# A change to a kernel

A Trainium2 kernel in Tile for eight cores. Each change is traced through the code before it is run; then its result is given, and at the end why.

## The inputs

From the reference program:

~~~python
kernel_name = 'mk_recurrent_d1_jaxref_r4_ec451e'
_drawn_inputs = setup_float32
def setup_float32(seed: int=0):
    np.random.seed(seed)
    _w = jnp.asarray
    def _L0_attn_setup():
        import jax, jax.numpy as jnp
        import numpy as np
        B, S, D = (4, 512, 256)
        key = jax.random.key(0)
        kx, kq, kk, kv = jax.random.split(key, 4)
        bound = float(np.sqrt(6.0 / (D + D)))
        return {'x': jax.random.normal(kx, (B, S, D), dtype=jnp.float32), 'WQ': jax.random.uniform(kq, (D, D), jnp.float32, -bound, bound), 'WK': jax.random.uniform(kk, (D, D), jnp.float32, -bound, bound), 'WV': jax.random.uniform(kv, (D, D), jnp.float32, -bound, bound)}
    _L0_attn_in = _L0_attn_setup()
    def _L0_ffn_setup():
        import jax, jax.numpy as jnp
        import numpy as np
        E = 8
        G = 4
        LG = 2
        TOPK = 2
        ROUTE_SCALE = 1.0
        def _grouped_mm(x, w, counts):
            counts = counts.astype(jnp.int32)
            if hasattr(jax.lax, 'ragged_dot'):
                return jax.lax.ragged_dot(x, w, counts)
            offs = jnp.cumsum(counts)
            eid = jnp.searchsorted(offs, jnp.arange(x.shape[0]), side='right')
            oh = jax.nn.one_hot(eid, w.shape[0], dtype=x.dtype)
            return jnp.einsum('nd,ne,edh->nh', x, oh, w)
        key = jax.random.key(0)
        ks = jax.random.split(key, 8)
        bs, slen, dim, hid, shid = (2, 512, 256, 128, 256)
        std = 0.02
        return {'x': jax.random.normal(ks[0], (bs, slen, dim), jnp.float32), 'w_gate': jax.random.normal(ks[1], (E, dim), jnp.float32) * std, 'w1': jax.random.normal(ks[2], (E, dim, hid), jnp.float32) * std, 'w2': jax.random.normal(ks[3], (E, hid, dim), jnp.float32) * std, 'w3': jax.random.normal(ks[4], (E, dim, hid), jnp.float32) * std, 'sw1': jax.random.normal(ks[5], (shid, dim), jnp.float32) * std, 'sw2': jax.random.normal(ks[6], (dim, shid), jnp.float32) * std, 'sw3': jax.random.normal(ks[7], (shid, dim), jnp.float32) * std, 'expert_bias': jnp.zeros((E,), jnp.float32)}
    _L0_ffn_in = _L0_ffn_setup()
    _d = {'L0_attn_x': _L0_attn_in['x'], 'L0_attn_WQ': _L0_attn_in['WQ'], 'L0_attn_WK': _L0_attn_in['WK'], 'L0_attn_WV': _L0_attn_in['WV'], 'L0_ffn_w_gate': _L0_ffn_in['w_gate'], 'L0_ffn_w1': _L0_ffn_in['w1'], 'L0_ffn_w2': _L0_ffn_in['w2'], 'L0_ffn_w3': _L0_ffn_in['w3'], 'L0_ffn_sw1': _L0_ffn_in['sw1'], 'L0_ffn_sw2': _L0_ffn_in['sw2'], 'L0_ffn_sw3': _L0_ffn_in['sw3'], 'L0_ffn_expert_bias': _L0_ffn_in['expert_bias']}
    _x0 = _d['L0_attn_x']
    _d['L0_attn_x'] = jax.random.normal(jax.random.fold_in(jax.random.key(0), 1), (8, 512, 256), dtype=_x0.dtype)
    del _x0
    return _d
def setup_float32(seed=0):
    import zlib
    import numpy as np
    out = dict(_drawn_inputs(seed))
    spreads = {'L0_ffn_expert_bias': (0.0, 0.8)}
    factors = {'L0_attn_WQ': 8.0,
     'L0_attn_WK': 8.0,
     'L0_attn_WV': 8.0,
     'L0_ffn_w_gate': 8.0,
     'L0_ffn_w1': 8.0,
     'L0_ffn_w2': 8.0,
     'L0_ffn_w3': 8.0,
     'L0_ffn_sw1': 8.0,
     'L0_ffn_sw2': 8.0,
     'L0_ffn_sw3': 8.0}
    for name, (base, spread) in spreads.items():
        noise = np.random.default_rng([zlib.crc32(name.encode()), seed]).standard_normal(out[name].shape)
        drawn = base * np.exp(spread * noise) if base else spread * noise
        out[name] = jnp.asarray(drawn.astype(out[name].dtype))
    for name, factor in factors.items():
        out[name] = (out[name] * factor).astype(out[name].dtype)
    return out
def setup_inputs():
    return {k: jnp.asarray(v).astype(jnp.bfloat16) for k, v in setup_float32(0).items()}
~~~

## The kernel

This version passes the check below.

~~~python
from contextlib import ExitStack
from concourse import bass, mybir
from concourse.libnrt import (
    PhysicalAddress,
    get_dma_mask_from_physical,
    logical_to_physical_core_id,
)
from concourse.masks import make_causal_mask, make_identity
BF = mybir.dt.bfloat16
F32 = mybir.dt.float32
AF = mybir.ActivationFunctionType
OP = mybir.AluOpType
AX = mybir.AxisListType
ET = mybir.EngineType
GROUPS = [list(range(8))]
BIG = 1e30
PADV = -3e38
def input_shard_spec():
    every = ("core_a", "core_b", "hbm")
    return {
        "L0_attn_x": (every, None, None),
        "L0_ffn_sw1": (every, None),
        "L0_ffn_sw2": (every, None),
        "L0_ffn_sw3": (every, None),
        "L0_ffn_w1": (every, None, None),
        "L0_ffn_w3": (every, None, None),
    }
def view(ap, off, dims):
    return bass.AP(ap.tensor, ap.offset + off, [list(ap.ap[0])] + [list(d) for d in dims])
def kernel(tc, ins, outs):
    nc = tc.nc
    x = ins["L0_attn_x"]
    out = outs[0]
    dma, act, dve, pe, pool = nc.sync, nc.scalar, nc.vector, nc.tensor, nc.gpsimd
    with ExitStack() as es:
        sb = es.enter_context(tc.sbuf_pool(name="sb", bufs=1))
        mm = es.enter_context(tc.psum_pool(name="mm", bufs=8))
        es.enter_context(tc.manual_schedule(engines={ET.PE, ET.Activation, ET.DVE, ET.Pool}))
        def T(name, shape, dt=BF):
            return sb.tile(shape, dt, name=name)
        def pmm():
            return mm.tile([128, 512], F32, name="mm_t")
        def ptp():
            return pmm()[:].bitcast(BF)[:, 0:512]
        xt = [T(f"xt{i}", [128, 2, 256]) for i in range(2)]
        xr = x[0].rearrange("(h t p) d -> h p t d", h=2, p=128)
        WQ, WK, WV = (T(n, [128, 2, 256]) for n in ("WQ", "WK", "WV"))
        sw = T("sw", [96, 256])
        w13 = T("w13", [128, 2, 2, 128])
        w2 = T("w2", [128, 8, 256])
        wg = T("wg", [8, 256])
        bias = T("bias", [128, 8])
        def wload(eng, t, key):
            eng.dma_start(out=t[:], in_=ins[key].rearrange("(k p) n -> p k n", p=128))
        dma.dma_start(out=xt[0][:], in_=xr[0])
        pool.dma_start(out=wg[:], in_=ins["L0_ffn_w_gate"][:, :])
        act.dma_start(out=xt[1][:], in_=xr[1])
        wload(dma, WQ, "L0_attn_WQ")
        wload(dma, WK, "L0_attn_WK")
        for i, key in enumerate(("L0_ffn_sw1", "L0_ffn_sw3", "L0_ffn_sw2")):
            dma.dma_start(out=sw[32 * i:32 * i + 32, :], in_=ins[key][:, :])
        wload(dma, WV, "L0_attn_WV")
        for i, key in enumerate(("L0_ffn_w1", "L0_ffn_w3")):
            dma.dma_start(out=w13[:, :, i, :], in_=ins[key][0].rearrange("(p k) h -> p k h", k=2))
        act.preload_act_table_set("natural_log_exp_and_others")
        def expert_loads():
            dve.memset(w2[0:1, 0, 0:1], 0.0)
            dma.dma_start(out=w2[:], in_=ins["L0_ffn_w2"].rearrange("g h d -> h g d"))
        def xtile(t):
            return xt[t // 2][:, t % 2, :]
        ones = T("ones", [128, 512])
        dve.memset(ones[:], 1.0)
        ident = T("ident", [128, 128])
        make_identity(nc, ident[:])
        eps = T("eps", [128, 1], F32)
        pool.memset(eps[:], 1e-5)
        pool.dma_start(out=bias[:], in_=ins["L0_ffn_expert_bias"][:].partition_broadcast(128))
        warm = pmm()
        def spin(n, cols=512):
            for _ in range(n):
                pe.matmul(warm[:, 0:cols], lhsT=ones[:, 0:128], rhs=ones[:, 0:cols], start=True, stop=True)
        spin(5)
        gp = T("gp", [128, 4, 22], F32)
        dve.memset(gp[:], PADV)
        Lg = T("Lg", [128, 4, 4, 7])
        dve.memset(Lg[:], -1.5)
        eidx = T("eidx", [128, 8], F32)
        geb = T("geb", [128, 8, 9])
        dve.memset(geb[:], 1.0)
        sel8 = T("sel8", [64, 8])
        zero64 = T("zero64", [64, 8], F32)
        dve.memset(zero64[:], 0.0)
        Z = T("Z", [128, 2, 120])
        dve.memset(Z[:], 0.0)
        with nc.allow_low_precision("0/1 selection"):
            dve.tensor_reduce(out=sel8[:], in_=ident[0:64, 0:64].rearrange("p (r e) -> p e r", e=8), axis=AX.X, op=OP.add)
        TRI = T("TRI", [64, 8], F32)
        dve.tensor_tensor_scan(out=TRI[:], data0=sel8[:], data1=zero64[:], initial=0.0, op0=OP.add, op1=OP.add)
        a8 = T("a8", [8, 8, 256])
        recv = T("recv", [64, 1], F32)
        swall = T("swall", [128, 8, 192])
        AB = T("AB", [64, 256])
        Rall = T("Rall", [128, 9, 16])
        pool.memset(Rall[:], 0.0)
        ev = [T(f"ev{q}", [128, 8, 256]) for q in range(4)]
        cc = es.enter_context(
            tc.collective(replica_groups=GROUPS, shared_outs=[a8[:], recv[:], Rall[:], swall[:], AB[:]] + [e[:] for e in ev], sems=11)
        )
        pos = T("pos", [128, 8], F32)
        soff = T("soff", [8, 8], F32)
        cmask = T("cmask", [128, 128])
        bcon = T("bcon", [128, 3, 4], F32)
        def pool_constants():
            pool.iota(eidx[:], pattern=[[1, 8]], base=0, channel_multiplier=0, allow_small_or_imprecise_dtypes=True)
            pool.iota(pos[:], pattern=[[256, 4], [1, 2]], base=0, channel_multiplier=2, allow_small_or_imprecise_dtypes=True)
            pool.iota(soff[:], pattern=[[-128, 8]], base=0, channel_multiplier=0, allow_small_or_imprecise_dtypes=True)
            pool.affine_select(out=soff[:], in_=soff[:], compare_op=OP.is_equal, fill=0.0, base=0, pattern=[[0, 8]],
                               channel_multiplier=1)
            make_causal_mask(nc, cmask[:], mask_val=-BIG)
            pool.tensor_copy(bcon[:, 1:3, :], view(bias[:], 0, [[1, 2], [2, 4]]))
            pool.tensor_tensor(out=bcon[:, 0, :], in0=bcon[:, 1, :], in1=bcon[:, 2, :], op=OP.add)
        def k2(ap):
            return ap.rearrange("p (k s) -> p k s", k=2)
        def bc8(ap4):
            return ap4.unsqueeze(2).to_broadcast([128, 4, 8])
        ps = {}
        def copy(eng, d, src):
            (eng.copy if eng is act else eng.tensor_copy)(d, src)
        def evict_half(d, key, m, eng):
            copy(eng, d[:, m, :], k2(ps[key])[:, m, :])
        def evict(d, key, eng):
            copy(eng, d[:], k2(ps[key]))
        st = T("st", [128, 4, 6], F32)
        mv = T("mv", [128, 4, 2], F32)
        vep = T("vep", [128, 4], F32)
        rstd = T("rstd", [128, 4], F32)
        xn = [T(f"xn{t}", [128, 256]) for t in range(4)]
        sq = T("sq", [128, 256])
        def stats(tiles):
            for t in tiles:
                dve.bn_stats(out=st[:, t, :], in_=xtile(t))
            for t in tiles:
                dve.bn_aggr(out=mv[:, t, :], in_=st[:, t, :])
        def stats_act(t, step):
            if step == 0:
                act.activation(out=sq[:], in_=xtile(t), func=AF.Copy, scale=1.0 / 256, accum_out=mv[:, t, 0:1])
            if step == 1:
                act.activation(out=sq[:], in_=xtile(t), func=AF.Square, scale=-1.0, bias=mv[:, t, 0:1], accum_out=mv[:, t, 1:2])
        def inv_std(h):
            s = slice(2 * h, 2 * h + 2)
            if h == 1:
                act.activation(out=vep[:, 2:3], in_=mv[:, 2, 1:2], func=AF.Ln, bias=eps[:])
                act.activation(out=vep[:, 3:4], in_=mv[:, 3, 1:2], func=AF.Ln, bias=eps[:], scale=1.0 / 256)
            else:
                act.activation(out=vep[:, s], in_=mv[:, s, 1], func=AF.Ln, bias=eps[:])
            act.activation(out=rstd[:, s], in_=vep[:, s], func=AF.Exp, scale=-0.5)
        def norm(t, eng):
            eng.tensor_scalar(out=xn[t][:], in0=xtile(t), scalar1=mv[:, t, 0:1], scalar2=rstd[:, t:t + 1],
                              op0=OP.subtract, op1=OP.mult)
        xnT = [T(f"xnT{h}", [128, 2, 256]) for h in range(2)]
        WT = [T(f"WT{i}", [128, 2, 256]) for i in range(2)]
        swm = T("swm", [128, 192])
        wgs = T("wgs", [128, 2, 8])
        def trans4(key, src):
            p = ps[key] = ptp()
            for a in range(2):
                for k in range(2):
                    o = k * 256 + a * 128
                    pe.transpose(p[:, o:o + 128], src[a][:, k * 128:(k + 1) * 128], ident[:])
        def xntrans(h):
            trans4(f"xnT{h}", [xn[2 * h][:], xn[2 * h + 1][:]])
        def swtrans():
            p = ps["sw"] = ptp()
            for k in range(2):
                pe.transpose(p[:, k * 96:(k + 1) * 96], sw[:, k * 128:(k + 1) * 128], ident[0:96, 0:96])
        def send_shared():
            inc = cc.remote_dma_broadcast_einops(swall[:], swm[:], remote_sem=cc.sems[7], repeat="R p f -> S p R f")
            cc.wait_inc(cc.sems[7], inc, acquire=[swall[:]])
        def wtrans(key, w):
            trans4(key, [w[:, 0, :], w[:, 1, :]])
        def wgtrans():
            p = ps["wg"] = ptp()
            for k in range(2):
                pe.transpose(p[:, k * 8:k * 8 + 8], wg[:, k * 128:(k + 1) * 128], ident[0:8, 0:8])
        def gate_weights():
            dve.tensor_copy(wgs[:], ps["wg"][:, 0:16].rearrange("p (k e) -> p k e", k=2))
        def logits(h):
            if "lg" not in ps:
                ps["lg"] = pmm()[:, 0:32]
            for t in range(2):
                o = (2 * h + t) * 8
                for k in range(2):
                    pe.matmul(ps["lg"][:, o:o + 8], lhsT=xnT[h][:, k, t * 128:(t + 1) * 128], rhs=wgs[:, k, :],
                              start=(k == 0), stop=(k == 1))
        M = T("M", [128, 2, 256])
        def qkmat():
            p = ps["M"] = pmm()
            for a in range(2):
                for n in range(2):
                    pe.matmul(p[:, a * 256:(a + 1) * 256], lhsT=WT[0][:, n, a * 128:(a + 1) * 128], rhs=WT[1][:, n, :],
                              start=(n == 0), stop=(n == 1))
        TT = [T(f"TT{h}", [128, 2, 256]) for h in range(2)]
        V = [T(f"V{h}", [128, 2, 256]) for h in range(2)]
        hT = [T(f"hT{t}", [128, 2, 128]) for t in range(4)]
        s1 = [T(f"s1{t}", [128, 2, 128]) for t in range(4)]
        def proj(key, W, h):
            p = ps[key] = pmm()[:]
            for m in range(2):
                for k in range(2):
                    pe.matmul(p[:, m * 256:(m + 1) * 256], lhsT=W(k, m), rhs=xnT[h][:, k, :],
                              start=(k == 0), stop=(k == 1))
        def queries(h):
            proj(f"TT{h}", lambda k, m: M[:, k, m * 128:(m + 1) * 128], h)
        def hidden(h, i):
            proj(f"p{i}{h}", lambda k, m: view(swall[:], 768 * m + 2 * i + k, [[6, 128]]), h)
        def values(h):
            p = ps[f"V{h}"] = pmm()[:]
            for t in range(2):
                for k in range(2):
                    pe.matmul(p[:, t * 256:(t + 1) * 256], lhsT=xnT[h][:, k, t * 128:(t + 1) * 128], rhs=WV[:, k, :],
                              start=(k == 0), stop=(k == 1))
        def part(key, t):
            return k2(ps[f"{key}{t // 2}"])[:, :, (t % 2) * 128:(t % 2 + 1) * 128]
        def hidden_silu(t):
            act.activation(out=s1[t][:], in_=part("p0", t), func=AF.Silu)
        def hidden_mult(t):
            dve.tensor_tensor(out=hT[t][:], in0=s1[t][:], in1=part("p1", t), op=OP.mult)
        P = [T(f"P{t}", [128, 512]) for t in range(4)]
        PT = [T(f"PT{t}", [128, 512]) for t in range(4)]
        nmx = T("nmx", [128, 4], F32)
        rsum = T("rsum", [128, 4], F32)
        def scores(t):
            p = ps[f"s{t}"] = pmm()
            h = t // 2
            for j in range(h + 1):
                n = 256 if j < h else (t % 2 + 1) * 128
                for m in range(2):
                    pe.matmul(p[:, j * 256:j * 256 + n], lhsT=TT[h][:, m, (t % 2) * 128:(t % 2 + 1) * 128],
                              rhs=xnT[j][:, m, 0:n], start=(m == 0), stop=(m == 1 and j < h))
            pe.matmul(p[:, t * 128:(t + 1) * 128], lhsT=ident[:], rhs=cmask[:], start=False, stop=True)
        def smax(t):
            dve.tensor_reduce(out=nmx[:, t:t + 1], in_=ps[f"s{t}"][:, 0:(t + 1) * 128], axis=AX.X, op=OP.max, negate=True)
        def sexp(t):
            n = (t + 1) * 128
            act.activation(out=P[t][:, 0:n], in_=ps[f"s{t}"][:, 0:n], func=AF.Exp, bias=nmx[:, t:t + 1],
                           accum_out=rsum[:, t:t + 1])
        def ptrans(t):
            p = ps[f"pt{t}"] = ptp()
            for j in range(t + 1):
                pe.transpose(p[:, j * 128:(j + 1) * 128], P[t][:, j * 128:(j + 1) * 128], ident[:])
        def ptcopy(t, eng):
            n = (t + 1) * 128
            (eng.copy if eng is act else eng.tensor_copy)(PT[t][:, 0:n], ps[f"pt{t}"][:, 0:n])
        mx = T("mx", [128, 4], F32)
        d2 = T("d2", [128, 4, 8], F32)
        exx = T("exx", [128, 4, 3, 4], F32)
        smx = T("smx", [128, 4], F32)
        rcs = T("rcs", [128, 4], F32)
        bs = T("bs", [128, 4, 12], F32)
        sc = T("sc", [128, 4, 8], F32)
        rg = T("rg", [128, 4, 4], F32)
        mp = T("mp", [128, 4, 8], F32)
        m8 = T("m8", [128, 4, 8], F32)
        i8 = T("i8", [128, 4, 8], mybir.dt.uint16)
        E = T("E", [128, 4, 2, 8])
        gpa = gp[:]
        def gate(step, eng=dve):
            if step == "mx":
                eng.tensor_reduce(out=mx[:], in_=ps["lg"].rearrange("p (t e) -> p t e", t=4), axis=AX.X, op=OP.max)
            if step == "d2":
                eng.tensor_tensor(out=d2[:], in0=ps["lg"].rearrange("p (t e) -> p t e", t=4), in1=bc8(mx[:]), op=OP.subtract)
            if step == "ex":
                act.activation(out=view(exx[:], 4, [[12, 4], [1, 4], [4, 2]]), in_=view(d2[:], 0, [[8, 4], [2, 4], [1, 2]]),
                               func=AF.Exp)
            if step == "gpe":
                eng.tensor_tensor(out=exx[:, :, 0, :], in0=exx[:, :, 1, :], in1=exx[:, :, 2, :], op=OP.add)
            if step == "sum":
                eng.tensor_reduce(out=smx[:], in_=exx[:, :, 1:3, :], axis=AX.XY, op=OP.add)
            if step == "bs":
                eng.tensor_tensor(out=bs[:], in0=view(bcon[:], 0, [[0, 4], [1, 12]]), in1=smx[:].unsqueeze(2).to_broadcast([128, 4, 12]),
                                  op=OP.mult)
            if step == "ss":
                eng.tensor_tensor(out=view(gp[:], 3, [[22, 4], [7, 3], [1, 4]]), in0=exx[:],
                                  in1=bs[:].rearrange("p t (b g) -> p t b g", b=3), op=OP.add)
            if step == "rc":
                eng.reciprocal(rcs[:], smx[:])
            if step == "sc":
                eng.tensor_tensor(out=view(sc[:], 0, [[8, 4], [1, 2], [2, 4]]), in0=exx[:, :, 1:3, :],
                                  in1=view(rcs[:], 0, [[1, 4], [0, 2], [0, 4]]), op=OP.mult)
            if step == "Lg":
                eng.tensor_tensor(out=Lg[:, :, :, 0:3], in0=view(gpa, 0, [[22, 4], [1, 4], [1, 3]]),
                                  in1=view(gpa, 3, [[22, 4], [1, 4], [0, 3]]), op=OP.is_ge)
                eng.tensor_tensor(out=Lg[:, :, :, 3:6], in0=view(gpa, 4, [[22, 4], [1, 4], [1, 3]]),
                                  in1=view(gpa, 3, [[22, 4], [1, 4], [0, 3]]), op=OP.is_gt)
            if step == "rg":
                eng.tensor_reduce(out=rg[:], in_=Lg[:], axis=AX.X, op=OP.add)
            if step == "mp":
                for e in range(2):
                    dve.scalar_tensor_tensor(out=view(mp[:], e, [[8, 4], [2, 4]]), in0=rg[:], scalar=-BIG,
                                             in1=view(gpa, 10 + 7 * e, [[22, 4], [1, 4]]), op0=OP.mult, op1=OP.min)
            if step == "top":
                for t in range(4):
                    dve.max(out=m8[:, t, :], in_=mp[:, t, :])
            if step == "ix":
                for t in range(4):
                    dve.max_index(out=i8[:, t, :], in_max=m8[:, t, :], in_values=mp[:, t, :])
            if step == "E":
                dve.tensor_tensor(out=E[:], in0=view(i8[:], 0, [[8, 4], [1, 2], [0, 8]]),
                                  in1=view(eidx[:], 0, [[0, 4], [0, 2], [1, 8]]), op=OP.is_equal)
        csend = T("csend", [8, 8], F32)
        def send_rows():
            inc = cc.remote_dma_broadcast_einops(a8[:], xn[0][0:8, :], remote_sem=cc.sems[0], repeat="R p f -> S p R f")
            cc.wait_inc(cc.sems[0], inc, acquire=[a8[:]])
        def counts():
            ps["cnt"] = pmm()[0:8, 0:1]
            for j in range(8):
                pe.matmul(ps["cnt"], lhsT=E[:, j // 2, j % 2, :], rhs=ones[:, 0:1], start=(j == 0), stop=(j == 7))
        def place_counts():
            dve.tensor_tensor(out=csend[:], in0=soff[:], in1=ps["cnt"].to_broadcast([8, 8]), op=OP.add)
        def send_counts():
            inc = cc.remote_dma_broadcast_einops(recv[:], csend[:].unsqueeze(2), remote_sem=cc.sems[1],
                                                 rearrange="R p S f -> S (R p) f")
            cc.wait_inc(cc.sems[1], inc, acquire=[recv[:]])
        x8 = T("x8", [128, 2, 8])
        ABm = T("ABm", [8, 256])
        B = T("B", [128, 64])
        EW = T("EW", [128, 4, 2, 8])
        G = T("G", [128, 8, 8])
        OHW = [T(f"OHW{h}", [128, 4, 64]) for h in range(2)]
        OT = [T(f"OT{h}", [64, 512]) for h in range(2)]
        S = [T(f"S{h}", [128, 4, 128]) for h in range(2)]
        H = T("H", [128, 64])
        def rows8():
            ps["x8"] = ptp()
            for k in range(2):
                pe.transpose(ps["x8"][:, k * 8:k * 8 + 8], a8[:, 0, k::2], ident[0:8, 0:8])
        def rows8_copy():
            dve.tensor_copy(x8[:], ps["x8"][:, 0:16].rearrange("p (k e) -> p k e", k=2))
        def first():
            p = ps["AB"] = pmm()[0:8, 0:256]
            for k in range(2):
                pe.matmul(p, lhsT=x8[:, k, :], rhs=w13[:, k, :, :], start=(k == 0), stop=(k == 1))
        def send_first():
            inc = cc.remote_dma_broadcast_einops(AB[:], ABm[:], remote_sem=cc.sems[8], repeat="R p f -> S (R p) f")
            cc.wait_inc(cc.sems[8], inc, acquire=[AB[:]])
        def btrans():
            p = ps["B"] = ptp()[:, 0:64]
            pe.transpose(p, AB[:, 128:256], ident[0:64, 0:64])
        def weigh(eng):
            eng.tensor_tensor(out=EW[:], in0=E[:], in1=view(sc[:], 0, [[8, 4], [0, 2], [1, 8]]), op=OP.mult)
        def thresholds():
            ps["thr"] = pmm()[:, 0:8]
            pe.matmul(ps["thr"], lhsT=recv[:].to_broadcast([64, 128]), rhs=TRI[:], start=True, stop=True)
        def segments(step):
            if step == 0:
                dve.tensor_tensor(out=geb[:, :, 1:9], in0=view(ps["thr"], 0, [[0, 8], [1, 8]]),
                                  in1=view(pos[:], 0, [[1, 8], [0, 8]]), op=OP.is_le)
            if step == 1:
                dve.tensor_tensor(out=G[:], in0=geb[:, :, 0:8], in1=geb[:, :, 1:9], op=OP.subtract)
        def onehot(h, eng):
            eng.tensor_tensor(out=view(OHW[h][:], 0, [[64, 4], [8, 8], [1, 8]]),
                              in0=view(G[:], h * 32, [[8, 4], [1, 8], [0, 8]]),
                              in1=view(EW[:], h * 32, [[8, 4], [0, 8], [1, 8]]), op=OP.mult)
        def otrans(h):
            p = ps[f"ot{h}"] = ptp()
            for j in range(4):
                pe.transpose(p[0:64, j * 128:(j + 1) * 128], OHW[h][:, j, :], ident[:])
        def otcopy(h, eng):
            (eng.copy if eng is act else eng.tensor_copy)(OT[h][:], ps[f"ot{h}"][0:64, :])
        def routed1(h):
            p = ps[f"S{h}"] = pmm()
            for j in range(4):
                pe.matmul(p[:, j * 128:(j + 1) * 128], lhsT=OT[h][:, j * 128:(j + 1) * 128], rhs=AB[:, 0:128],
                          start=True, stop=True)
        def routed_silu(h):
            act.activation(out=S[h][:], in_=ps[f"S{h}"][:].rearrange("p (j n) -> p j n", j=4), func=AF.Silu)
        def routed2():
            p = ps["C"] = pmm()[:, 0:64]
            for j in range(8):
                pe.matmul(p, lhsT=S[j // 4][:, j % 4, :], rhs=OHW[j // 4][:, j % 4, :], start=(j == 0), stop=(j == 7))
        tot = T("tot", [128, 16])
        def routed_total():
            with nc.allow_low_precision("eight terms, rounded once"):
                dve.tensor_reduce(out=tot[:], in_=Rall[:].rearrange("p r f -> p f r"), axis=AX.X, op=OP.add)
        def routed_mult():
            dve.tensor_tensor(out=H[:], in0=ps["C"], in1=B[:], op=OP.mult)
        def routed_out():
            p = ps["R"] = pmm()[:, 0:16]
            for c in range(2):
                for g in range(8):
                    pe.matmul(p[:, c * 8:c * 8 + 8], lhsT=w2[:, g, c * 128:(c + 1) * 128], rhs=H[:, 8 * g:8 * g + 8],
                              start=(g == 0), stop=(g == 7))
        def send_routed():
            for rank, to0, incs in arms([ET.Pool]):
                if rank == 0:
                    cc.wait_inc(cc.sems[2], sum(incs[1:]), acquire=[Rall[:]])
                else:
                    cc.remote_dma(Rall[:, rank, :], Rall[:, 0, :], remote_sem=cc.sems[2], local_sem=cc.sems[9], **to0)
        def arms(engines):
            for arm in tc.SwitchCoreId(engines, n=256):
                rank = arm.logical % 8
                phys = [logical_to_physical_core_id(arm.logical - rank + r, arm.node_id_4, trn_type="TRN2")
                        for r in range(8)]
                pa0 = PhysicalAddress.from_phys(phys[0])
                masks = [get_dma_mask_from_physical(p, phys[0]) for p in phys]
                yield rank, dict(pid=pa0.pnc, routing_id=pa0.rid, dma_engine_mask=masks[rank]), \
                    [m.bit_count() for m in masks]
        def settle():
            for rank, to0, incs in arms([ET.Pool]):
                if rank:
                    cc.wait_inc(cc.sems[9], incs[rank] * 6, acquire_for_writing=[Rall[:]] + [y[:] for y in yt], block_collective=True)
        gt = [T(f"gt{t}", [128, 256]) for t in range(4)]
        yt = [T(f"y{t}", [128, 256]) for t in range(4)]
        tmp = [T(f"tmp{t}", [128, 256]) for t in range(4)]
        o8 = T("o8", [8, 256])
        def attend(t):
            p = ps[f"o{t}"] = pmm()
            for j in range(t + 1):
                pe.matmul(p[:, 0:256], lhsT=PT[t][:, j * 128:(j + 1) * 128], rhs=V[j // 2][:, j % 2, :],
                          start=(j == 0), stop=(j == t))
        def sw2T(m):
            return view(swall[:], 4 + m, [[6, 256]])
        def share(t):
            p = ps[f"g{t}"] = pmm()
            for m in range(2):
                pe.matmul(p[:, 0:256], lhsT=hT[t][:, m, :], rhs=sw2T(m), start=(m == 0), stop=(m == 1))
        def share_silu(t):
            act.activation(out=gt[t][:], in_=ps[f"g{t}"][:, 0:256], func=AF.Silu)
        def weigh_out(t):
            dve.scalar_tensor_tensor(out=tmp[t][:], in0=ps[f"o{t}"][:, 0:256], scalar=rsum[:, t:t + 1], in1=gt[t][:],
                                     op0=OP.mult, op1=OP.mult)
        ot = [T(f"ov{t}", [128, 256]) for t in range(4)]
        def normalise(t):
            act.activation(out=ot[t][:], in_=ps[f"o{t}"][:, 0:256], func=AF.Copy, scale=rsum[:, t:t + 1])
        def weigh_normal(t, eng):
            eng.tensor_tensor(out=tmp[t][:], in0=ot[t][:], in1=gt[t][:], op=OP.mult)
        def add_input(t, eng):
            eng.tensor_tensor(out=yt[t][:], in0=tmp[t][:], in1=xtile(t), op=OP.add)
        order = []
        def pieces(t):
            if t == order[0]:
                return [(0, 64, cc.sems[3 + t]), (64, 128, cc.sems[10])]
            return [(0, 128, cc.sems[3 + t])]
        def send_out(t):
            order.append(t)
            landed = [order[-2]] if len(order) > 1 else []
            if len(order) == 4:
                landed.append(t)
            for rank, to0, incs in arms([ET.Pool, ET.SP]):
                if rank == 0:
                    r0 = 8 if t == 0 else 0
                    pool.dma_start(out=out[0, t * 128 + r0:(t + 1) * 128, :], in_=yt[t][r0:128, :])
                    for u in landed:
                        for a, b, sem in pieces(u):
                            cc.wait_inc(sem, sum(incs[1:]), acquire=[ev[u][a:b]])
                            dma.dma_start(out=out[1:8, u * 128 + a:u * 128 + b, :].rearrange("b p d -> p b d"),
                                          in_=ev[u][a:b, 1:8, :])
                else:
                    for a, b, sem in pieces(t):
                        cc.remote_dma(ev[t][a:b, rank, :], yt[t][a:b], remote_sem=sem, local_sem=cc.sems[9], **to0)
        g8 = T("g8", [8, 256])
        t8 = T("t8", [8, 256])
        y8 = T("y8", [8, 256])
        def attend8():
            act.activation(out=o8[:], in_=ps["o0"][0:8, 0:256], func=AF.Copy, scale=rsum[0:8, 0:1])
        def share8():
            p = ps["g8"] = pmm()[:, 0:16]
            for c in range(2):
                for m in range(2):
                    pe.matmul(p[:, c * 8:c * 8 + 8], lhsT=view(swall[:], 768 * c + 4 + m, [[6, 128]]), rhs=hT[0][:, m, 0:8],
                              start=(m == 0), stop=(m == 1))
        def first_rows(step):
            if step == 0:
                p = ps["y8"] = pmm()[0:8, 0:256]
                for c in range(2):
                    pe.matmul(p[:, c * 128:(c + 1) * 128], lhsT=tot[:, c * 8:c * 8 + 8], rhs=ident[:], start=True, stop=True)
            if step == 1:
                act.activation(out=g8[:], in_=ps["y8"], func=AF.Silu)
            if step == 2:
                dve.tensor_tensor(out=t8[:], in0=o8[:], in1=g8[:], op=OP.mult)
            if step == 3:
                dve.tensor_tensor(out=y8[:], in0=t8[:], in1=xt[0][0:8, 0, :], op=OP.add)
                for rank, to0, incs in arms([ET.SP]):
                    if rank == 0:
                        dma.dma_start(out=out[0, 0:8, :], in_=y8[:])
        pool_constants()
        stats([0, 1])
        stats_act(3, 0)
        wgtrans()
        gate_weights()
        wtrans("WQ", WQ)
        inv_std(0)
        stats([2])
        wtrans("WK", WK)
        stats_act(3, 1)
        norm(0, dve)
        spin(1, 256)
        norm(1, dve)
        swtrans()
        inv_std(1)
        evict(WT[1], "WK", dve)
        send_rows()
        xntrans(0)
        evict(WT[0], "WQ", dve)
        spin(1, 256)
        copy(act, view(swm[:], 0, [[1, 2], [2, 3], [6, 32]]), view(ps["sw"], 0, [[96, 2], [32, 3], [1, 32]]))
        norm(3, dve)
        evict(xnT[0], "xnT0", act)
        qkmat()
        send_shared()
        norm(2, dve)
        rows8()
        logits(0)
        act.mul(M[:], k2(ps["M"][:]), 1.0 / 16)
        xntrans(1)
        rows8_copy()
        first()
        evict(xnT[1], "xnT1", act)
        queries(0)
        copy(dve, ABm[:], ps["AB"])
        queries(1)
        send_first()
        evict_half(TT[0], "TT0", 0, dve)
        evict_half(TT[0], "TT0", 1, act)
        logits(1)
        evict_half(TT[1], "TT1", 0, dve)
        evict_half(TT[1], "TT1", 1, act)
        scores(0)
        scores(1)
        gate("mx")
        expert_loads()
        smax(0)
        scores(2)
        gate("d2")
        smax(1)
        gate("ex")
        scores(3)
        sexp(0)
        gate("sum")
        gate("gpe", pool)
        smax(2)
        sexp(1)
        gate("bs", pool)
        ptrans(0)
        hidden(1, 0)
        gate("ss", pool)
        smax(3)
        sexp(2)
        ptrans(1)
        hidden(1, 1)
        gate("Lg")
        sexp(3)
        ptcopy(0, dve)
        gate("rg")
        values(0)
        gate("rc")
        gate("mp")
        gate("sc", pool)
        gate("top")
        act.preload_act_table(AF.Silu)
        hidden(0, 1)
        dve.reciprocal(rsum[:], rsum[:])
        gate("ix")
        btrans()
        hidden(0, 0)
        gate("E")
        ptcopy(1, dve)
        weigh(pool)
        counts()
        evict_half(V[0], "V0", 1, dve)
        hidden_silu(0)
        place_counts()
        hidden_silu(2)
        hidden_mult(0)
        send_counts()
        hidden_silu(3)
        hidden_mult(2)
        hidden_silu(1)
        share(0)
        evict_half(V[0], "V0", 0, act)
        hidden_mult(3)
        share(2)
        share_silu(0)
        hidden_mult(1)
        thresholds()
        copy(act, B[:], ps["B"])
        attend(0)
        share_silu(2)
        attend(1)
        segments(0)
        weigh_out(0)
        attend8()
        share(1)
        share(3)
        segments(1)
        add_input(0, pool)
        share_silu(1)
        onehot(0, dve)
        values(1)
        share_silu(3)
        onehot(1, dve)
        otrans(0)
        send_out(0)
        weigh_out(1)
        evict_half(V[1], "V1", 1, act)
        otrans(1)
        evict_half(V[1], "V1", 0, act)
        otcopy(0, dve)
        ptrans(2)
        add_input(1, pool)
        ptrans(3)
        otcopy(1, dve)
        routed1(0)
        ptcopy(2, dve)
        routed1(1)
        send_out(1)
        ptcopy(3, dve)
        routed_silu(0)
        attend(2)
        routed_silu(1)
        attend(3)
        weigh_out(2)
        routed2()
        add_input(2, dve)
        share8()
        send_out(2)
        routed_mult()
        copy(act, Rall[:, 8, :], ps["g8"])
        weigh_out(3)
        routed_out()
        add_input(3, dve)
        copy(dve, Rall[:, 0, :], ps["R"])
        send_routed()
        send_out(3)
        routed_total()
        first_rows(0)
        first_rows(1)
        first_rows(2)
        first_rows(3)
        settle()
~~~

## The check

Each version is built for the chip and then run in the instruction-level simulator with its race detector on. The run must end, and the outputs must be finite and agree with the reference within bounds. A version can fail by a data race, a semaphore race, a deadlock, NaN or inf, wrong values, a read of memory that it has not written, or a refusal by the build. The simulator fills memory that was never written with NaN and refuses most reads of bytes that still belong to an earlier tile. Tile gives a tile its slot at its first write; tiles of one tag take their slots in the order in which the code first writes them, while other ready work may be reordered; a deadlock over slots is found when the kernel is built.

## Change 1, to the kernel above

~~~diff
--- before.py
+++ after.py
@@ -441,20 +441,20 @@
             if t == order[0]:
                 return [(0, 64, cc.sems[3 + t]), (64, 128, cc.sems[10])]
             return [(0, 128, cc.sems[3 + t])]
+        def land(u, incs):
+            for a, b, sem in pieces(u):
+                cc.wait_inc(sem, sum(incs[1:]), acquire=[ev[u][a:b]])
+                dma.dma_start(out=out[1:8, u * 128 + a:u * 128 + b, :].rearrange("b p d -> p b d"), in_=ev[u][a:b, 1:8, :])
         def send_out(t):
             order.append(t)
-            landed = [order[-2]] if len(order) > 1 else []
-            if len(order) == 4:
-                landed.append(t)
             for rank, to0, incs in arms([ET.Pool, ET.SP]):
                 if rank == 0:
+                    for u in order[-2:-1]:
+                        land(u, incs)
                     r0 = 8 if t == 0 else 0
-                    pool.dma_start(out=out[0, t * 128 + r0:(t + 1) * 128, :], in_=yt[t][r0:128, :])
-                    for u in landed:
-                        for a, b, sem in pieces(u):
-                            cc.wait_inc(sem, sum(incs[1:]), acquire=[ev[u][a:b]])
-                            dma.dma_start(out=out[1:8, u * 128 + a:u * 128 + b, :].rearrange("b p d -> p b d"),
-                                          in_=ev[u][a:b, 1:8, :])
+                    dma.dma_start(out=out[0, t * 128 + r0:(t + 1) * 128, :], in_=yt[t][r0:128, :])
+                    if len(order) == 4:
+                        land(t, incs)
                 else:
                     for a, b, sem in pieces(t):
                         cc.remote_dma(ev[t][a:b, rank, :], yt[t][a:b], remote_sem=sem, local_sem=cc.sems[9], **to0)
@@ -486,152 +486,148 @@
         pool_constants()
         stats([0, 1])
         stats_act(3, 0)
+        stats_act(3, 1)
+        stats([2])
         wgtrans()
-        gate_weights()
         wtrans("WQ", WQ)
         inv_std(0)
-        stats([2])
+        gate_weights()
         wtrans("WK", WK)
-        stats_act(3, 1)
+        evict(WT[0], "WQ", act)
         norm(0, dve)
         spin(1, 256)
-        norm(1, dve)
+        evict(WT[1], "WK", dve)
         swtrans()
         inv_std(1)
-        evict(WT[1], "WK", dve)
+        spin(1, 256)
         send_rows()
+        norm(1, dve)
+        copy(act, view(swm[:], 0, [[1, 2], [2, 3], [6, 32]]), view(ps["sw"], 0, [[96, 2], [32, 3], [1, 32]]))
+        qkmat()
+        norm(2, dve)
+        send_shared()
+        norm(3, dve)
         xntrans(0)
-        evict(WT[0], "WQ", dve)
-        spin(1, 256)
-        copy(act, view(swm[:], 0, [[1, 2], [2, 3], [6, 32]]), view(ps["sw"], 0, [[96, 2], [32, 3], [1, 32]]))
-        norm(3, dve)
-        evict(xnT[0], "xnT0", act)
-        qkmat()
-        send_shared()
-        norm(2, dve)
+        act.mul(M[:], k2(ps["M"][:]), 1.0 / 16)
         rows8()
-        logits(0)
-        act.mul(M[:], k2(ps["M"][:]), 1.0 / 16)
+        evict(xnT[0], "xnT0", dve)
         xntrans(1)
         rows8_copy()
+        logits(0)
+        evict(xnT[1], "xnT1", dve)
+        queries(0)
+        queries(1)
+        evict(TT[0], "TT0", act)
+        logits(1)
         first()
-        evict(xnT[1], "xnT1", act)
-        queries(0)
-        copy(dve, ABm[:], ps["AB"])
-        queries(1)
+        evict(TT[1], "TT1", act)
+        gate("mx")
+        scores(0)
+        gate("d2")
+        scores(1)
+        gate("ex")
+        smax(0)
+        copy(act, ABm[:], ps["AB"])
+        scores(2)
+        gate("gpe", pool)
+        gate("sum")
+        expert_loads()
+        sexp(0)
+        smax(1)
         send_first()
-        evict_half(TT[0], "TT0", 0, dve)
-        evict_half(TT[0], "TT0", 1, act)
-        logits(1)
-        evict_half(TT[1], "TT1", 0, dve)
-        evict_half(TT[1], "TT1", 1, act)
-        scores(0)
-        scores(1)
-        gate("mx")
-        expert_loads()
-        smax(0)
-        scores(2)
-        gate("d2")
-        smax(1)
-        gate("ex")
         scores(3)
-        sexp(0)
-        gate("sum")
-        gate("gpe", pool)
+        gate("bs", dve)
+        sexp(1)
         smax(2)
-        sexp(1)
-        gate("bs", pool)
         ptrans(0)
-        hidden(1, 0)
         gate("ss", pool)
+        gate("sc", pool)
         smax(3)
+        ptrans(1)
         sexp(2)
-        ptrans(1)
-        hidden(1, 1)
+        hidden(0, 0)
+        gate("rc")
         gate("Lg")
         sexp(3)
-        ptcopy(0, dve)
+        ptrans(2)
         gate("rg")
-        values(0)
-        gate("rc")
+        hidden(0, 1)
         gate("mp")
-        gate("sc", pool)
+        ptcopy(0, act)
         gate("top")
         act.preload_act_table(AF.Silu)
-        hidden(0, 1)
         dve.reciprocal(rsum[:], rsum[:])
+        hidden(1, 0)
         gate("ix")
-        btrans()
-        hidden(0, 0)
+        hidden(1, 1)
         gate("E")
         ptcopy(1, dve)
         weigh(pool)
         counts()
-        evict_half(V[0], "V0", 1, dve)
+        ptcopy(2, dve)
         hidden_silu(0)
+        values(0)
         place_counts()
-        hidden_silu(2)
+        hidden_silu(1)
         hidden_mult(0)
         send_counts()
+        values(1)
         hidden_silu(3)
+        hidden_mult(1)
+        hidden_silu(2)
+        share(0)
+        evict(V[0], "V0", act)
+        hidden_mult(3)
         hidden_mult(2)
-        hidden_silu(1)
-        share(0)
-        evict_half(V[0], "V0", 0, act)
-        hidden_mult(3)
-        share(2)
+        thresholds()
         share_silu(0)
-        hidden_mult(1)
-        thresholds()
-        copy(act, B[:], ps["B"])
+        share(3)
+        evict(V[1], "V1", act)
+        segments(0)
         attend(0)
-        share_silu(2)
-        attend(1)
-        segments(0)
+        share(1)
+        segments(1)
         weigh_out(0)
         attend8()
-        share(1)
-        share(3)
-        segments(1)
-        add_input(0, pool)
+        attend(1)
+        onehot(0, pool)
+        share(2)
         share_silu(1)
-        onehot(0, dve)
-        values(1)
+        add_input(0, dve)
+        ptrans(3)
+        onehot(1, dve)
+        share_silu(2)
+        send_out(0)
+        otrans(0)
+        weigh_out(1)
         share_silu(3)
-        onehot(1, dve)
-        otrans(0)
-        send_out(0)
-        weigh_out(1)
-        evict_half(V[1], "V1", 1, act)
         otrans(1)
-        evict_half(V[1], "V1", 0, act)
-        otcopy(0, dve)
-        ptrans(2)
-        add_input(1, pool)
-        ptrans(3)
+        otcopy(0, act)
+        attend(2)
+        add_input(1, dve)
         otcopy(1, dve)
+        ptcopy(3, act)
+        btrans()
+        send_out(1)
         routed1(0)
-        ptcopy(2, dve)
+        weigh_out(2)
+        copy(act, B[:], ps["B"])
         routed1(1)
-        send_out(1)
-        ptcopy(3, dve)
         routed_silu(0)
-        attend(2)
+        attend(3)
+        add_input(2, dve)
+        send_out(2)
         routed_silu(1)
-        attend(3)
-        weigh_out(2)
-        routed2()
-        add_input(2, dve)
         share8()
-        send_out(2)
-        routed_mult()
         copy(act, Rall[:, 8, :], ps["g8"])
         weigh_out(3)
+        routed2()
+        add_input(3, dve)
+        routed_mult()
+        send_out(3)
         routed_out()
-        add_input(3, dve)
         copy(dve, Rall[:, 0, :], ps["R"])
         send_routed()
-        send_out(3)
         routed_total()
         first_rows(0)
         first_rows(1)
~~~

### Trace

1. The diff, hunk by hunk.
   - `pieces`/`land`/`send_out`: the landing code becomes a helper. On rank 0 it now comes before the store of `yt[t]`, and that store moves from the Pool queue to SP. It touches `ev`, `sems[3..6]`, `sems[10]` and `out`.
   - Schedule, opening: `stats_act(3, 1)` and `stats([2])` go earlier, `gate_weights` later. WT evictions, norms, `qkmat`, `xntrans` and `send_shared` are reordered, and `evict(xnT…)` moves to DVE.
   - Schedule, gate and scores: `first` and the `ABm` copy go later (copy on Act); TT evictions become whole; `bs` goes to DVE; `sc` goes earlier, next to `ss`; `rc` stays before `Lg`.
   - Schedule, tail: the order of hidden, values, share, attend, `btrans` and routed changes. PSUM tag `mm_t` has 8 slots.

2. `send_out`, by hand.
   - t=0: `order=[0]`, `order[-2:-1]` is empty, nothing lands.
   - t=1: the slice is `[0]`, so 0 lands in two pieces, on `sems[3]` and `sems[10]`.
   - t=2 lands 1. t=3 lands 2, then `land(3)`, since the length is 4.
   - Each tile lands exactly once, as with the old `landed` list. Other ranks send 2+1+1+1 pieces plus one routed send, so six local increments meet `incs[rank] * 6`. The `out` rows are disjoint: row block 0 by the store, 1:8 by the landing, and rows 0 to 7 of tile 0 by `first_rows`. The counts hold.

3. Does the store on SP bring any illegal operand? It is bf16 to bf16 from SBUF, a plain copy. The Trainium skill's page on DMA assigns plain transfers to SP/ACT and casts to GpSimd. It is legal.

4. Opening, producers before consumers.
   - `stats_act(3, 0)` writes `mv[:, 3, 0:1]` before step 1 uses it as bias. `stats([2])` precedes `inv_std(1)`, and both `mv` entries are there.
   - `gate_weights` follows `wgtrans`. `WT[0]` and `WT[1]` are evicted before `qkmat`.
   - `send_rows` reads `xn[0]` after `norm(0)`. `swm` is copied before `send_shared`.
   - `xntrans(0)` comes after norms 0 and 1, `xntrans(1)` after norms 2 and 3. `M` is scaled before `queries`.
   - `first` reads `x8` after `rows8_copy`. Every read here finds its writer above it.

5. PSUM slots while opening: warm, wg, WQ, WK and sw make at most five. Around the scores, TT0, TT1, lg, AB, s0, s1 and s2 make at most seven, even if nothing were freed. `scores(3)` would be the eighth, and lg and AB have had their last readers by then. No cycle.

6. Gate chain, in the new order:
   - `mx` writes `mx`; `d2` reads it; `ex` fills `exx[:, :, 1:3, :]`.
   - `gpe` on Pool fills `exx[:, :, 0, :]`. `sum` writes `smx`.
   - `bs` on DVE reads `smx` and `bcon`, both written. `ss` on Pool reads `exx` and `bs`, both written.
   - `sc` on Pool: `in0=exx[:, :, 1:3, :], in1=view(rcs[:], 0, [[1, 4], [0, 2], [0, 4]])`. Who has written `rcs`?

7. The only writer of `rcs` is `eng.reciprocal(rcs[:], smx[:])` under `step == "rc"`. The single call is `gate("rc")`. In the new list the lines read `gate("ss", pool)`, `gate("sc", pool)`, `smax(3)`, `ptrans(1)`, `sexp(2)`, `hidden(0, 0)`, `gate("rc")`, so the read is issued before the write in the code.
   - In the version before, the order was `gate("rc")`, `gate("mp")`, `gate("sc", pool)`, with the writer first.
   - Could dependency tracking put the reciprocal first? Dependencies follow the order of the code. The read in `sc` has no earlier write to depend on, and the later reciprocal becomes a write after a read, which must wait for `sc`. The engines are also manually scheduled.
   - Could an earlier initialisation cover it? `gp`, `Lg`, `geb`, `Z` and `Rall` get a memset; `rcs = T("rcs", [128, 4], F32)` gets none. There is no loop, so no earlier trip left a value.
   - The read is therefore of 16 bytes per partition that nothing has written, on every core and every schedule. The tile does not even have its slot, since that comes at its first write.

8. What would follow if the read were allowed: memory is NaN, so `sc` holds NaN, `weigh` puts it in `EW`, both `OHW` products become NaN, and then routed1, `C`, `H`, `R`, `tot`, `g8` and rows 0 to 7 of the output. The NaN comes after the unwritten read.

9. Correction to the scope of step 6: the rest of the chain is sound. `Lg` reads `gp` after `ss`, then come `rg`, `mp`, `top`, `ix`, `E`. `weigh` comes after both `sc` and `E`. Only `rc` is displaced.

10. Tail, producers.
   - `ptrans(1)` follows `sexp(1)`, `ptrans(2)` follows `sexp(2)`, and `ptrans(3)` follows `sexp(3)`.
   - Each `hidden_mult` follows its `hidden_silu`, and each `share` its `hidden_mult`. V0 is evicted before `attend(0)`, V1 before `attend(2)`. `ptcopy(3)` precedes `attend(3)`.
   - `onehot(0, pool)` reads `G` and `EW`, both in SBUF, so GpSimd touches no PSUM. `btrans` and the `B` copy precede `routed_mult`.

11. Tail, slots. After `hidden(1, 1)`: pt1, pt2 and four p tiles, with pt0 copied out by Act before. `counts` then makes seven at most. By `share(0)` the live ones are p00, p10, p01, p11, V0, V1 and g0, seven. `thresholds` finds the V0 eviction and the mults above it. No deadlock follows.

12. Ranking: the read of `rcs` in `sc` is certain on every schedule and is met in the middle of the gate chain, ahead of any NaN at an output. The other places close. The forecast is a failure on a read of memory that was never written; NaN in the output would be the second name for the same fault.

Verdict before the run: it reads memory that it has not written, or goes out of bounds (chance of passing: 3 in 100).

### Result

The version read memory that it had not written, or went out of bounds.

~~~text
concourse.bass_interp.WorkerFailure: Worker process crashed during simulation: 1 (exit code 1), 2 (exit code 1), 3 (exit code 1), 4 (exit code 1), 5 (exit code 1), 6 (exit code 1), 7 (exit code 1), 8 (exit code 1)
Worker 1 raised RuntimeError: Attempt to read data for sbuf tensor rcs_214 (id: 82) accessed memory that's uninitialized
(The other workers' errors are in this exception's `raised`, and on stderr.)
~~~

## Trying a fix

Step 7 found this fault: "rcs_214 (id: 82)" is the tile read by `gate("sc", pool)` on all eight workers before `gate("rc")` writes it. A repair must put the reciprocal first; moving `rc` up keeps the earlier `sc` that the change wanted.

~~~diff
--- before.py
+++ after.py
@@ -542,4 +542,5 @@
         ptrans(0)
         gate("ss", pool)
+        gate("rc")
         gate("sc", pool)
         smax(3)
@@ -547,5 +548,4 @@
         sexp(2)
         hidden(0, 0)
-        gate("rc")
         gate("Lg")
         sexp(3)
~~~

`gate("sum")` has written `smx` well above the new place, so `rcs` is filled from valid data and `sc` depends on that write. The move adds no PSUM tile and changes no count. DVE takes the reciprocal after `smax(2)`, which waits only for `scores(2)`, so no cycle arises. What remains is a fault hidden behind the first one, in the reordered tail or the landings; the producers and the eight slots close there when recounted. Chance of passing: 93 in 100.

The patched version passed the check.

The run confirms that the patched version finishes without an unwritten read or a race and with outputs within bounds; it was not run on a chip. The patch cures the fault. It gives up the later place of `gate("rc")`, so on DVE the reciprocal now comes before `smax(3)`. Moving `gate("sc", pool)` below the old place of `gate("rc")` would also give the read its writer, but would give up the earlier `sc`.

## Why change 1 failed

The rule is in the code, and the message confirms it: a consumer written before its only producer is not ordered after it by dependency tracking. In the original kernel the order `gate("rc")`, `gate("mp")`, `gate("sc", pool)` protected these lines. A chip would be harmed (not run): `sc` would be scaled by leftover bytes, and the routed rows would be wrong.

The trace in hindsight. Step 7 decided it.

Step 1 is false in "`rc` stays before `Lg`": in the original list `gate("rc")` follows `gate("Lg")` and `gate("rg")`, so it was moved ahead of both. Its statement that the landing now comes before the store holds only for the earlier tile: on the fourth call `land(t, incs)` still stands after the store.

Step 11 is false in "the live ones are p00, p10, p01, p11, V0, V1 and g0, seven": all four `hidden_silu` calls and `hidden_mult(0)` and `hidden_mult(1)` already precede `share(0)`, so p00, p01 and p10 have had their last readers and four remain: p11, V0, V1, g0.

The pass of the patched version shows that, in the simulator, the remaining reordering, the slots and the store moved to SP hold together; no run tested any of them alone.

To carry over. When a hand-written instruction list is reordered, find for each step moved earlier, and for each reader of what a step moved later writes, the calls that write its operands, and check that those it needs still stand above it; dependency tracking cannot supply a write that comes later in the code.
